# A change to a kernel

A Trainium2 kernel in Tile for eight cores. Each change is traced through the code before it is run; then its result is given, and at the end why.

## The inputs

From the reference program:

~~~python
kernel_name = 'mk_conv_seq_d2_conv_nchw256_57440d'
~~~

The reference program's inputs, by name, type and shape, before any split over the cores:

~~~text
x: bfloat16 [4, 256, 64, 64]
L0_conv_q_weight: bfloat16 [32, 256]
L0_conv_k_weight: bfloat16 [32, 256]
L0_conv_v_weight: bfloat16 [256, 256]
L0_conv_gamma: bfloat16 [1]
L1_conv_wf: bfloat16 [32, 256]
L1_conv_bf: bfloat16 [32]
L1_conv_wg: bfloat16 [32, 256]
L1_conv_bg: bfloat16 [32]
L1_conv_wh: bfloat16 [32, 256]
L1_conv_bh: bfloat16 [32]
L1_conv_wv: bfloat16 [256, 32]
L1_conv_bv: bfloat16 [256]
L1_conv_gamma: bfloat16 [1]
~~~

## The kernel

This version passes the check below.

~~~python
import concourse.bass as bass
import concourse.tile as tile
from concourse import mybir
from concourse.masks import make_identity
from concourse.libnrt import (
    PhysicalAddress,
    get_dma_mask_from_physical,
    logical_to_physical_core_id,
)
F32 = mybir.dt.float32
BF16 = mybir.dt.bfloat16
F16 = mybir.dt.float16
AF = mybir.ActivationFunctionType
OP = mybir.AluOpType
AX = mybir.AxisListType
ET = mybir.EngineType
HALF = 2048
QC = 256
NCH = HALF // QC
MS = 4096.0
PIECE = 512
def input_shard_spec():
    return {"x": (("core_a", "core_b"), None, None, None)}
def kernel(tc, ins, outs):
    nc = tc.nc
    out = outs[0].rearrange("b (t p) h w -> p b t (h w)", p=128)
    x = ins["x"].rearrange("b (t p) h w -> p (b t) (h w)", p=128)
    import contextlib
    with contextlib.ExitStack() as es:
        const = es.enter_context(tc.sbuf_pool(name="const", bufs=1))
        work = es.enter_context(tc.sbuf_pool(name="work", bufs=2))
        ppool = es.enter_context(tc.sbuf_pool(name="pp", bufs=4))
        ps_s = es.enter_context(tc.psum_pool(name="ps_s", bufs=2))
        ps_b = es.enter_context(tc.psum_pool(name="ps_b", bufs=1))
        scratch = {"tags": [0, 1, 2, 3], "n": 0}
        def bank(shape, dt, name, tag=None):
            if tag is None:
                tag = scratch["tags"][scratch["n"] % len(scratch["tags"])]
                scratch["n"] += 1
            return ps_b.tile(shape, dt, name=name, tag=f"b{tag}")
        pid = nc.sync.partition_id()
        half = pid % 2
        identb = const.tile([128, 128], BF16, name="identb")
        identh = const.tile([128, 128], F16, name="identh")
        make_identity(nc, identb[:])
        make_identity(nc, identh[:])
        xsb = const.tile([128, 2, 2 * HALF], BF16, name="xsb")
        qk_nat = const.tile([64, 256], BF16, name="qk_nat")
        fgh_nat = const.tile([96, 256], BF16, name="fgh_nat")
        wv_nat = const.tile([128, 2, 256], BF16, name="wv_nat")
        wv1_nat = const.tile([128, 2, 32], BF16, name="wv1_nat")
        nc.scalar.dma_start(out=qk_nat[0:32], in_=ins["L0_conv_q_weight"][:, :])
        nc.scalar.dma_start(out=qk_nat[32:64], in_=ins["L0_conv_k_weight"][:, :])
        nc.scalar.dma_start(
            out=wv_nat[:],
            in_=ins["L0_conv_v_weight"][:, :].rearrange("(t p) c -> p t c", p=128),
        )
        for j in range(2):
            for h, off in ((0, half * HALF), (1, (1 - half) * HALF)):
                nc.sync.dma_start(
                    out=xsb[:, :, h * HALF + j * 1024 : h * HALF + (j + 1) * 1024],
                    in_=x[:, :, bass.ds(off + j * 1024, 1024)],
                )
        for i, w in enumerate(["wf", "wg", "wh"]):
            nc.sync.dma_start(
                out=fgh_nat[32 * i : 32 * i + 32], in_=ins["L1_conv_" + w][:, :]
            )
        nc.sync.dma_start(
            out=wv1_nat[:],
            in_=ins["L1_conv_wv"][:, :].rearrange("(t p) c -> p t c", p=128),
        )
        gam0 = const.tile([128, 1], BF16, name="gam0")
        gam1 = const.tile([128, 1], BF16, name="gam1")
        nc.sync.dma_start(
            out=gam0[:], in_=ins["L0_conv_gamma"][:].unsqueeze(0).to_broadcast([128, 1])
        )
        nc.sync.dma_start(
            out=gam1[:], in_=ins["L1_conv_gamma"][:].unsqueeze(0).to_broadcast([128, 1])
        )
        bcol = const.tile([128, 4], BF16, name="bcol")
        nc.gpsimd.memset(bcol[:], 0.0)
        nc.sync.dma_start(out=bcol[0:32, 0:1], in_=ins["L1_conv_bf"][:].unsqueeze(1))
        nc.sync.dma_start(out=bcol[64:96, 0:1], in_=ins["L1_conv_bf"][:].unsqueeze(1))
        nc.sync.dma_start(out=bcol[0:32, 1:2], in_=ins["L1_conv_bg"][:].unsqueeze(1))
        nc.sync.dma_start(out=bcol[0:32, 2:3], in_=ins["L1_conv_bh"][:].unsqueeze(1))
        bv_row = const.tile([1, 256], BF16, name="bv_row")
        nc.sync.dma_start(out=bv_row[:], in_=ins["L1_conv_bv"][:].unsqueeze(0))
        gam = const.tile([128, 2], F32, name="gam")
        bias = const.tile([128, 2], F32, name="bias")
        kbias = const.tile([128, 1], F32, name="kbias")
        nc.vector.memset(kbias[:], 0.0)
        nc.vector.memset(kbias[32:33, :], MS)
        nc.vector.memset(kbias[96:97, :], MS)
        bh = const.tile([32, 1], BF16, name="bh")
        def small_vectors():
            nc.vector.tensor_copy(gam[:, 0:1], gam0[:])
            nc.vector.tensor_copy(gam[:, 1:2], gam1[:])
            nc.vector.tensor_copy(bias[:], bcol[:, 0:2])
            nc.vector.memset(bias[32:33, 1:2], MS)
            nc.vector.tensor_copy(bh[:], bcol[0:32, 2:3])
        flag_i = const.tile([1, 1], mybir.dt.int32, name="flag_i")
        ident1 = const.tile([128, 128], F32, name="ident1")
        nc.gpsimd.tensor_copy(ident1[:], identb[:])
        ones = const.tile([128, 1], BF16, name="ones")
        nc.vector.memset(ones[:], 1.0)
        wq = const.tile([128, 2, 128], BF16, name="wq")
        wk = const.tile([128, 2, 192], BF16, name="wk")
        wf = const.tile([128, 2, 128], BF16, name="wf")
        wg = const.tile([128, 2, 128], BF16, name="wg")
        wh = const.tile([128, 2, 32], BF16, name="wh")
        wvT = const.tile([128, 2, 256], BF16, name="wvT")
        wv1 = const.tile([33, 256], F16, name="wv1")
        wv1b = const.tile([32, 256], BF16, name="wv1b")
        qa = const.tile([128, HALF], F16, name="qa")
        ka = const.tile([128, HALF], F16, name="ka")
        sq = const.tile([128, 2, HALF], BF16, name="sq")
        va = const.tile([128, 32, 258], F16, name="va")
        fa = const.tile([128, HALF], F16, name="fa")
        ga = const.tile([128, HALF], F16, name="ga")
        ha = const.tile([128, 32, 34], F16, name="ha")
        y16 = const.tile([128, 2, HALF], F16, name="y16")
        mxall = const.tile([128, 16, 16], F32, name="mxall")
        mx0 = const.tile([128, 16, 16], F32, name="mx0")
        mcol = const.tile([128, NCH, 2, 2], F16, name="mcol")
        gbuf = const.tile([128, 4, 8, 2, PIECE], BF16, name="gbuf")
        for t in (wq, wk, wf, wg):
            nc.vector.memset(t[:], 0.0)
        nc.gpsimd.memset(va[:, :, 256:257], 1.0)
        nc.gpsimd.memset(ga[64:128, :], 0.0)
        nc.gpsimd.memset(ga[96:97, :], MS)
        nc.gpsimd.memset(ha[:, :, 32:34], 1.0)
        def clamp_copy(eng, dst, src):
            eng(dst, src)
        def wt_qk():
            pt = bank([128, 2, 64], BF16, "pt")
            for c in range(2):
                nc.tensor.transpose(
                    pt[:, c, :], qk_nat[:, c * 128 : c * 128 + 128], identb[0:64, 0:64]
                )
            nc.vector.tensor_copy(wq[:, :, 0:32], pt[:, :, 0:32])
            nc.vector.tensor_copy(wq[:, :, 64:96], pt[:, :, 0:32])
            nc.vector.tensor_copy(wk[:, :, 64:96], pt[:, :, 32:64])
        def wt_v():
            pt = bank([128, 2, 256], BF16, "pt")
            for c in range(2):
                for o in range(2):
                    nc.tensor.transpose(
                        pt[:, c, o * 128 : o * 128 + 128],
                        wv_nat[:, o, c * 128 : c * 128 + 128],
                        identb[:],
                    )
            nc.scalar.copy(wvT[:], pt[:])
        def wt_l1():
            pt = bank([128, 2, 96], BF16, "pt")
            for c in range(2):
                nc.tensor.transpose(
                    pt[:, c, :], fgh_nat[:, c * 128 : c * 128 + 128], identb[0:96, 0:96]
                )
            nc.vector.tensor_copy(wf[:, :, 0:32], pt[:, :, 0:32])
            nc.vector.tensor_copy(wf[:, :, 64:96], pt[:, :, 0:32])
            nc.vector.tensor_copy(wg[:, :, 0:32], pt[:, :, 32:64])
            nc.vector.tensor_copy(wh[:], pt[:, :, 64:96])
            pt = bank([32, 256], BF16, "pt")
            for c in range(2):
                nc.tensor.transpose(pt[:, c * 128 : c * 128 + 128], wv1_nat[:, c, :], identb[:])
            nc.vector.tensor_copy(wv1[0:32, :], pt[:])
            nc.vector.tensor_copy(wv1b[:], pt[:])
            pb = bank([1, 256], F32, "pb")
            nc.tensor.matmul(pb[:], bh[:], wv1b[:], start=True, stop=True)
            nc.vector.tensor_tensor(wv1[32:33, :], pb[:], bv_row[:], OP.add)
        def proj_q(j):
            js = slice(j * 512, j * 512 + 512)
            pq = ps_s.tile([128, 512], F32, name="pq", tag="s")
            for c in range(2):
                nc.tensor.matmul(pq[:], wq[:, c, :], xsb[:, c, js], start=(c == 0), stop=(c == 1))
            nc.vector.tensor_copy(qa[:, js], pq[:])
            nc.vector.tensor_tensor(sq[:, 0, js], qa[:, js], qa[:, js], OP.mult)
        def proj_k(j):
            js = slice(j * 512, j * 512 + 512)
            pk = ps_s.tile([128, 512], F32, name="pk", tag="s")
            for h in range(2):
                for c in range(2):
                    nc.tensor.matmul(
                        pk[:],
                        wk[:, c, 64:192] if h == 0 else wk[:, c, 0:128],
                        xsb[:, c, h * HALF + j * 512 : h * HALF + j * 512 + 512],
                        start=(h == 0 and c == 0), stop=(h == 1 and c == 1),
                    )
            nc.scalar.activation(ka[:, js], pk[:], AF.Identity, bias=kbias[:])
            nc.vector.tensor_tensor(sq[:, 1, js], ka[:, js], ka[:, js], OP.mult)
        vorder = [t for j in range(16) for t in (j, 16 + j)]
        def proj_v(i):
            pv = bank([128, 2, 256], F32, "pv")
            t0, t1 = vorder[2 * i], vorder[2 * i + 1]
            for k, t in enumerate((t0, t1)):
                for c in range(2):
                    nc.tensor.matmul(
                        pv[:, k, :], xsb[:, c, t * 128 : t * 128 + 128], wvT[:, c, :],
                        start=(c == 0), stop=(c == 1),
                    )
            eng = nc.vector.tensor_copy if i in (5, 8, 10, 12, 14) else nc.scalar.copy
            eng(va[:, bass.ds(t0, 2, step=16), 0:256], pv[:])
        def norms1():
            pn = bank([128, 2, 16], F32, "pn")
            pn2 = bank([128, 16], F32, "pn2")
            for t in range(16):
                ts = slice(t * 128, t * 128 + 128)
                for dst, a, r in ((pn[:, 0], 0, 0), (pn[:, 1], 1, 0), (pn2[:], 1, 64)):
                    nc.tensor.matmul(
                        dst[:, t : t + 1], sq[r : r + 32, a, ts], ones[r : r + 32, :],
                        start=True, stop=True,
                    )
            nm = work.tile([128, 3], F32, name="nm")
            nc.vector.reduce_max(nm[:, 0:2], pn[:], axis=AX.X)
            nc.vector.reduce_max(nm[:, 2:3], pn2[:], axis=AX.X)
            nc.vector.tensor_tensor(nm[:, 1:2], nm[:, 1:2], nm[:, 2:3], OP.max)
            return nm
        def norms2(nm):
            pr = bank([1, 2, 128], F32, "prn")
            for k in range(2):
                nc.tensor.transpose(pr[:, k, :], nm[:, k : k + 1], ident1[:])
            n2 = work.tile([1, 2], F32, name="n2")
            nc.vector.reduce_max(n2[:], pr[:], axis=AX.X)
            fl = work.tile([1, 1], F32, name="fl")
            nc.vector.tensor_tensor(fl[:], n2[:, 0:1], n2[:, 1:2], OP.mult)
            nc.vector.tensor_scalar(flag_i[:], fl[:], 3600.0, None, OP.is_gt)
        def max_unit(qt, kt, mx, cq, kc, n=64):
            pm = [bank([128, 2, QC], F32, "pm") for r in range(2)]
            for t in range(2):
                q0 = cq * QC + t * 128
                for r in range(2):
                    nc.tensor.matmul(
                        pm[r][:, t, :],
                        qt[64 * r : 64 * r + n, q0 : q0 + 128],
                        kt[64 * r : 64 * r + n, kc * QC : kc * QC + QC],
                        start=True, stop=True,
                    )
            for r in range(2):
                nc.vector.reduce_max(
                    mx[:, 2 * cq : 2 * cq + 2, 2 * kc + r], pm[r][:], axis=AX.X
                )
        def max_rows(qt, mx, c, lo, hi, mc):
            mm = work.tile([128, 2], F32, name="mm", tag="mm", bufs=2)
            nc.vector.reduce_max(mm[:], mx[:, 2 * c : 2 * c + 2, lo:hi], axis=AX.X)
            nc.vector.tensor_scalar(mc, mm[:], -1.0 / MS, None, OP.mult)
            for t in range(2):
                q0 = c * QC + t * 128
                for r in (32, 96):
                    nc.sync.dma_start(
                        out=qt[r : r + 1, q0 : q0 + 128].rearrange("o (p z) -> o p z", z=1),
                        in_=mc[:, t : t + 1],
                    )
        stiles, ptiles, accs = {}, {}, {}
        def S(L, c, j):
            qt, kt = ((qa, ka), (fa, ga))[L]
            s = ps_s.tile([128, 2, 2, QC], F32, name="s", tag="s")
            for jj in range(2):
                for r in range(2):
                    k0 = (2 * j + jj) * 128
                    nc.tensor.matmul(
                        s[:, r, jj, :],
                        kt[64 * r : 64 * r + 64, k0 : k0 + 128],
                        qt[64 * r : 64 * r + 64, c * QC : c * QC + QC],
                        start=True, stop=True,
                    )
            p = ppool.tile([128, 2, 2, QC], BF16, name="p", tag="p")
            nc.scalar.activation(p[:], s[:], AF.Exp)
            ptiles[L, c, j] = p
        def PV0(c, j):
            if j == 0:
                accs[0, c] = [
                    bank([128, 257], F32, f"acc{t}", 2 * (c % 2) + t) for t in range(2)
                ]
            acc, p = accs[0, c], ptiles.pop((0, c, j))
            for t in range(2):
                for r in range(2):
                    for jj in range(2):
                        nc.tensor.matmul(
                            acc[t][:],
                            p[:, r, jj, t * 128 : t * 128 + 128],
                            va[:, 16 * r + 2 * j + jj, 0:257],
                            start=(j == 0 and r == 0 and jj == 0),
                            stop=(j == 7 and r == 1 and jj == 1),
                        )
        def PV1(c, j, tag, first, last):
            if first:
                both = bank([128, 2, 64], F32, "both", tag)
                accs[1, c] = [both[:, t, 0:33] for t in range(2)] + [both]
            acc, p = accs[1, c], ptiles.pop((1, c, j))
            for t in range(2):
                for r in range(2):
                    for jj in range(2):
                        nc.tensor.matmul(
                            acc[t],
                            p[:, r, jj, t * 128 : t * 128 + 128],
                            ha[:, 16 * r + 2 * j + jj, 0:33],
                            start=(first and r == 0 and jj == 0 and t == 0),
                            stop=(last and r == 1 and jj == 1),
                            skip_group_check=True,
                        )
        def norm_out(L, c):
            acc = accs.pop((L, c))
            nv = (256, 33)[L]
            os = []
            for t in range(2):
                rc = work.tile([128, 1], F32, name="rc", tag="rc", bufs=4)
                nc.vector.reciprocal(rc[:], acc[t][:, 256 - 224 * L : 257 - 224 * L])
                o = work.tile([128, nv], F16, name=f"o{L}", tag=f"o{L}", bufs=4)
                if L == 0:
                    rg = work.tile([128, 1], F32, name="rg", tag="rg", bufs=4)
                    nc.vector.tensor_tensor(rg[:], rc[:], gam[:, 0:1], OP.mult)
                    nc.scalar.activation(o[:], acc[t][:, 0:nv], AF.Copy, scale=rg[:])
                else:
                    nc.vector.tensor_scalar(
                        o[:], acc[t][:, 0:nv], rc[:], gam[:, L : L + 1], OP.mult, OP.mult
                    )
                os.append(o)
            return os
        def y_part(c, os):
            cs = slice(c * QC, c * QC + QC)
            pT = bank([128, 2, QC], F16, "pT")
            for t in range(2):
                for h in range(2):
                    nc.tensor.transpose(
                        pT[:, h, t * 128 : t * 128 + 128],
                        os[t][:, h * 128 : h * 128 + 128], identh[:],
                    )
            nc.vector.tensor_tensor(y16[:, :, cs], pT[:], xsb[:, :, cs], OP.add)
        def fgh_part(c):
            cs = slice(c * QC, c * QC + QC)
            pf = bank([128, 2, QC], F32, "pf")
            for w, k in ((wf, 0), (wg, 1)):
                for h in range(2):
                    nc.tensor.matmul(
                        pf[:, k, :], w[:, h, :], y16[:, h, cs], start=(h == 0), stop=(h == 1)
                    )
            ph = bank([128, 2, 32], F32, "ph")
            for t in range(2):
                for h in range(2):
                    q0 = c * QC + t * 128
                    nc.tensor.matmul(
                        ph[:, t, :], y16[:, h, q0 : q0 + 128], wh[:, h, :],
                        start=(h == 0), stop=(h == 1),
                    )
            nc.scalar.activation(ga[0:64, cs], pf[0:64, 1, :], AF.Identity, bias=bias[0:64, 1:2])
            nc.scalar.activation(fa[:, cs], pf[:, 0, :], AF.Identity, bias=bias[:, 0:1])
            nc.vector.tensor_copy(ha[:, 2 * c : 2 * c + 2, 0:32], ph[:])
        order = es.enter_context(
            tc.manual_schedule(engines={ET.PE, ET.Activation, ET.DVE})
        )
        wt_qk()
        wt_v()
        for j in (0, 1):
            proj_q(j)
        for j in (0, 1):
            proj_k(j)
        for j in (2, 3):
            proj_q(j)
        for i in range(4):
            proj_v(i)
        for j in (2, 3):
            proj_k(j)
        for i in range(4, 7):
            proj_v(i)
        nm = norms1()
        for i in range(7, 10):
            proj_v(i)
        norms2(nm)
        for i in range(10, 16):
            proj_v(i)
        small_vectors()
        wt_l1()
        unsafe = nc.values_load(flag_i[:])
        with tc.If(unsafe > 0):
            for c in range(NCH):
                for kc in range(NCH):
                    max_unit(qa, ka, mx0, c, kc)
                max_rows(qa, mx0, c, 0, 16, mcol[:, c, 0, :])
        with tc.collective(
            replica_groups=[list(range(8))], shared_outs=[ga[:], ha[:], gbuf[:]], sems=12
        ) as cc:
            xs, outsem = cc.sems[0:8], cc.sems[8:12]
            def exchange(i):
                gs = slice(i * QC, i * QC + QC)
                for arm in tc.SwitchCoreId([ET.Pool], n=128):
                    me = arm.pa
                    to = PhysicalAddress.from_phys(me.phys ^ 1)
                    mask = get_dma_mask_from_physical(me.phys, me.phys ^ 1)
                    kw = dict(
                        remote_sem=xs[i], pid=to.pnc, routing_id=to.rid, dma_engine_mask=mask
                    )
                    cc.remote_dma(ga[64:96, gs], ga[0:32, gs], **kw)
                    cc.remote_dma(
                        ha[:, 16 + 2 * i : 18 + 2 * i, :].rearrange("p a b -> p (a b)"),
                        ha[:, 2 * i : 2 * i + 2, :].rearrange("p a b -> p (a b)"),
                        **kw,
                    )
                cc.wait_inc(xs[i], 32, acquire=[ga[64:96, gs], ha[:, 16 + 2 * i : 18 + 2 * i, :]])
            now = {"pe": 0.0, "dve": 0.0}
            small = [0]
            def cost(pe, dve):
                now["pe"] += pe
                if dve:
                    now["dve"] = max(now["dve"], now["pe"]) + dve
            def x0_part(os, tag):
                px = bank([33, QC], F16, "px", tag)
                for t in range(2):
                    nc.tensor.transpose(px[:, t * 128 : t * 128 + 128], os[t][:], identh[:])
                x0 = work.tile([33, QC], F16, name="x0", tag="x0")
                nc.vector.tensor_copy(x0[:], px[:])
                return x0
            ots = {}
            def out_part(c, x0, tag):
                i = c // 2
                whole = i in ots
                if not whole:
                    ots[i] = work.tile([128, 2, PIECE], BF16, name="ot", tag="ot", bufs=4)
                ot = ots[i]
                po = bank([128, 2, QC], F32, "po", tag)
                for h in range(2):
                    nc.tensor.matmul(
                        po[:, h, :], wv1[:, h * 128 : h * 128 + 128], x0[:], start=True, stop=True
                    )
                o0 = (c % 2) * QC
                nc.vector.tensor_tensor(
                    ot[:, :, o0 : o0 + QC], po[:], y16[:, :, c * QC : c * QC + QC], OP.add
                )
                if not whole:
                    return
                nc.sync.dma_start(out=out[:, 0, :, i * PIECE : i * PIECE + PIECE], in_=ot[:])
                for arm in tc.SwitchCoreId([ET.Pool], n=256):
                    lg, node = arm.logical, arm.node_id_4
                    root = logical_to_physical_core_id(lg - lg % 8, node)
                    if lg % 8 == 0:
                        inc = 0
                        for r in range(1, 8):
                            src = logical_to_physical_core_id(lg + r, node)
                            inc += get_dma_mask_from_physical(src, root).bit_count()
                        cc.wait_inc(outsem[i], inc, acquire=[gbuf[:, i]])
                        for r in range(1, 8):
                            n0 = (r % 2) * HALF + i * PIECE
                            nc.gpsimd.dma_start(
                                out=out[:, r // 2, :, n0 : n0 + PIECE], in_=gbuf[:, i, r]
                            )
                    else:
                        to = PhysicalAddress.from_phys(root)
                        cc.remote_dma(
                            gbuf[:, i, lg % 8].rearrange("p a b -> p (a b)"),
                            ot[:].rearrange("p a b -> p (a b)"),
                            remote_sem=outsem[i],
                            pid=to.pnc, routing_id=to.rid,
                            dma_engine_mask=get_dma_mask_from_physical(arm.pa.phys, root),
                        )
            early = [0, 1]
            segs = [(0, "A"), (1, "A"), (2, "F"), (0, "B"), (3, "F"), (1, "B")]
            segs += [(c, "F") for c in range(4, NCH)]
            keys = {"A": range(NCH - 1), "B": range(NCH - 1, NCH), "F": range(NCH)}
            steps = [(0, c, c, "F", j, j == 0, j == 7) for c in range(NCH) for j in range(8)]
            first = {}
            for i, (c, ph) in enumerate(segs):
                first[i] = len(steps)
                for j in keys[ph]:
                    steps.append((1, i, c, ph, j, j == keys[ph][0], j == keys[ph][-1]))
            N0 = 8 * NCH
            def rows(c, ph):
                ks = keys[ph]
                max_rows(
                    fa, mxall, c, 2 * ks[0], 2 * ks[-1] + 2, mcol[:, c, int(ph == "B"), :]
                )
                cost(0, 0.35)
            saved, wts = {}, {}
            def weights(c):
                d = work.tile([128, 2], F32, name="d", tag="d")
                e = work.tile([128, 2, 2], F32, name="e", tag="e")
                w = const.tile([128, 2, 2], F32, name=f"w{c}")
                nc.vector.tensor_tensor(d[:], mcol[:, c, 0, :], mcol[:, c, 1, :], OP.subtract)
                for k, sc in ((0, -MS), (1, MS)):
                    nc.vector.tensor_scalar(e[:, k, :], d[:], sc, 0.0, OP.mult, OP.min)
                cost(0, 0.3)
                wts[c] = w
                return lambda: nc.scalar.activation(w[:], e[:], AF.Exp)
            def prescale(c):
                for t in range(2):
                    nc.vector.tensor_scalar(
                        saved[c][:, t, :], saved[c][:, t, :], wts[c][:, 0, t : t + 1], None, OP.mult
                    )
                cost(0, 0.25)
            def save(c):
                both = accs.pop((1, c))[2]
                saved[c] = const.tile([128, 2, 33], F32, name=f"saved{c}")
                nc.vector.tensor_copy(saved[c][:], both[:, :, 0:33])
                cost(0, 0.2)
            def merge(c):
                acc = accs.pop((1, c))
                os = []
                for t in range(2):
                    u = work.tile([128, 33], F32, name="u", tag="u", bufs=4)
                    nc.vector.scalar_tensor_tensor(
                        u[:], acc[t], wts[c][:, 1, t : t + 1], saved[c][:, t, :], OP.mult, OP.add
                    )
                    rc = work.tile([128, 1], F32, name="rc", tag="rc", bufs=4)
                    nc.vector.reciprocal(rc[:], u[:, 32:33])
                    o = work.tile([128, 33], F16, name="o1", tag="o1", bufs=4)
                    nc.vector.tensor_scalar(o[:], u[:], rc[:], gam[:, 1:2], OP.mult, OP.mult)
                    os.append(o)
                cost(0, 0.9)
                return os
            later = []
            def rows_b(c, k):
                rows(c, "B")
                act = weights(c)
                later.append((k + 2, act))
                later.append((k + 4, lambda: prescale(c)))
            fill = []
            for i, (c, ph) in enumerate(segs):
                due = first[i] - 7
                for kc in keys[ph]:
                    start = 8 * (max(c, kc) + 1) + (3 if kc < c else 6)
                    def unit(k, c=c, kc=kc, n=32 if ph == "B" else 64):
                        max_unit(fa, ga, mxall, c, kc, n)
                        cost(0.27, 1.2)
                    fill.append([start, due, unit, False])
                if ph == "B":
                    after = first[segs.index((c, "A"))] + len(keys["A"]) - 2
                    fill.append([after, due, lambda k, c=c: rows_b(c, k), i])
                else:
                    fill.append([0, due, lambda k, c=c, ph=ph: rows(c, ph), i])
                for f in fill:
                    if f[3] is False:
                        f[3] = (i,)
            for n in range(len(fill) - 2, -1, -1):
                fill[n][1] = min(fill[n][1], fill[n + 1][1] - 1)
            def place(f, k):
                fill.remove(f)
                f[2](k)
            def place_fill(k, must):
                ok = []
                for f in fill:
                    waits = not isinstance(f[3], tuple) and any(g[3] == (f[3],) for g in fill)
                    if f[0] <= k and not waits:
                        ok.append(f)
                if ok and (now["dve"] <= now["pe"] + (0.3 if k < N0 else 0.5) or ok[0][1] <= k):
                    place(ok[0], k)
            def finish(i):
                print("DBG finish", i, len([f for f in fill if f[3] in (i, (i,))]), len(fill), now)
                for f in [f for f in fill if f[3] in (i, (i,))]:
                    place(f, first[i])
            def scores(k):
                if k < len(steps):
                    L, i, c, ph, j, fst, lst = steps[k]
                    if L == 1 and fst:
                        finish(i)
                    S(L, c, j)
            scores(0)
            scores(1)
            for k, (L, i, c, ph, j, fst, lst) in enumerate(steps):
                start = now["pe"]
                if L == 0:
                    scratch["tags"] = [2 - 2 * (c % 2), 3 - 2 * (c % 2)]
                    PV0(c, j)
                    scores(k + 2)
                    cost(1.33, 0)
                else:
                    small[0] = (i + 1) % 2
                    scratch["tags"] = [2, 3]
                    scores(k + 2)
                    PV1(c, j, i % 2, fst, lst)
                    cost(0.6, 0)
                due = [e for e in later if e[0] <= k]
                for e in due:
                    later.remove(e)
                    e[1]()
                if not (L == 0 and j == 0):
                    place_fill(k, False)
                if L == 1:
                    now["pe"] = max(now["pe"], start + 0.93)
                if not lst:
                    continue
                if L == 0:
                    os = norm_out(0, c)
                    cost(0, 0.5)
                    def y_step(c=c, os=os):
                        y_part(c, os)
                        cost(0.53, 0.35)
                    def f_step(c=c):
                        fgh_part(c)
                        exchange(c)
                        cost(0.6, 0.2)
                    later += [(k + 2, y_step), (k + 3, f_step)]
                elif ph == "A":
                    save(c)
                else:
                    os = merge(c) if ph == "B" else norm_out(1, c)
                    cost(0, 0.9 if ph == "F" else 0)
                    def x_step(c=c, os=os, k=k):
                        x0 = x0_part(os, small[0])
                        cost(0.15, 0.3)
                        def o_step():
                            out_part(c, x0, small[0])
                            cost(0.3, 0.65)
                        later.append((k + 6, o_step))
                    later.append((k + 3, x_step))
            while later:
                later.pop(0)[1]()
~~~

## The check

Each version is built for the chip and then run in the instruction-level simulator with its race detector on. The run must end, and the outputs must be finite and agree with the reference within bounds. A version can fail by a data race, a semaphore race, a deadlock, NaN or inf, wrong values, a read of memory that it has not written, or a refusal by the build. The simulator fills memory that was never written with NaN and refuses most reads of bytes that still belong to an earlier tile. Tile gives a tile its slot at its first write; tiles of one tag take their slots in the order in which the code first writes them, while other ready work may be reordered; a deadlock over slots is found when the kernel is built.

## Change 1, to the kernel above

~~~diff
--- before.py
+++ after.py
@@ -119,8 +119,8 @@
         ga = const.tile([128, HALF], F16, name="ga")
         ha = const.tile([128, 32, 34], F16, name="ha")
         y16 = const.tile([128, 2, HALF], F16, name="y16")
-        mxall = const.tile([128, 16, 16], F32, name="mxall")
-        mx0 = const.tile([128, 16, 16], F32, name="mx0")
+        mxall = const.tile([128, 16, 17], F32, name="mxall")
+        mx0 = const.tile([128, 16, 8], F32, name="mx0")
         mcol = const.tile([128, NCH, 2, 2], F16, name="mcol")
         gbuf = const.tile([128, 4, 8, 2, PIECE], BF16, name="gbuf")
         for t in (wq, wk, wf, wg):
@@ -198,7 +198,7 @@
                         pv[:, k, :], xsb[:, c, t * 128 : t * 128 + 128], wvT[:, c, :],
                         start=(c == 0), stop=(c == 1),
                     )
-            eng = nc.vector.tensor_copy if i in (5, 8, 10, 12, 14) else nc.scalar.copy
+            eng = nc.vector.tensor_copy if i > 5 else nc.scalar.copy
             eng(va[:, bass.ds(t0, 2, step=16), 0:256], pv[:])
         def norms1():
             pn = bank([128, 2, 16], F32, "pn")
@@ -356,26 +356,33 @@
             proj_k(j)
         for j in (2, 3):
             proj_q(j)
-        for i in range(4):
-            proj_v(i)
+        proj_v(0)
+        proj_v(1)
         for j in (2, 3):
             proj_k(j)
-        for i in range(4, 7):
-            proj_v(i)
+        proj_v(2)
+        proj_v(3)
         nm = norms1()
-        for i in range(7, 10):
-            proj_v(i)
+        proj_v(4)
+        proj_v(5)
         norms2(nm)
-        for i in range(10, 16):
-            proj_v(i)
-        small_vectors()
-        wt_l1()
         unsafe = nc.values_load(flag_i[:])
         with tc.If(unsafe > 0):
-            for c in range(NCH):
-                for kc in range(NCH):
-                    max_unit(qa, ka, mx0, c, kc)
-                max_rows(qa, mx0, c, 0, 16, mcol[:, c, 0, :])
+            for t in range(16):
+                for jk in range(4):
+                    for r in range(2):
+                        pm = bank([128, 512], F32, "pm")
+                        nc.tensor.matmul(
+                            pm[:],
+                            qa[64 * r : 64 * r + 64, t * 128 : t * 128 + 128],
+                            ka[64 * r : 64 * r + 64, jk * 512 : jk * 512 + 512],
+                            start=True, stop=True,
+                        )
+                        nc.vector.reduce_max(
+                            mx0[:, t, 2 * jk + r : 2 * jk + r + 1], pm[:], axis=AX.X
+                        )
+                if t % 2:
+                    max_rows(qa, mx0, t // 2, 0, 8, mcol[:, t // 2, 0, :])
         with tc.collective(
             replica_groups=[list(range(8))], shared_outs=[ga[:], ha[:], gbuf[:]], sems=12
         ) as cc:
@@ -462,12 +469,42 @@
                 for j in keys[ph]:
                     steps.append((1, i, c, ph, j, j == keys[ph][0], j == keys[ph][-1]))
             N0 = 8 * NCH
+            runs = {}
             def rows(c, ph):
                 ks = keys[ph]
-                max_rows(
-                    fa, mxall, c, 2 * ks[0], 2 * ks[-1] + 2, mcol[:, c, int(ph == "B"), :]
-                )
+                hi = 2 * ks[-1] + 2
+                if c in runs:
+                    assert ph == "F"
+                    nc.vector.reduce_max(mxall[:, 2 * c : 2 * c + 2, 16], runs[c][:], axis=AX.X)
+                    hi = 17
+                    cost(0, 0.6)
+                max_rows(fa, mxall, c, 2 * ks[0], hi, mcol[:, c, int(ph == "B"), :])
                 cost(0, 0.35)
+            def copied_unit(k, c, kc):
+                m = ps_s.tile([128, 2, 2, QC], F32, name="s", tag="s")
+                for t in range(2):
+                    q0 = c * QC + t * 128
+                    for r in range(2):
+                        nc.tensor.matmul(
+                            m[:, r, t, :],
+                            fa[64 * r : 64 * r + 64, q0 : q0 + 128],
+                            ga[64 * r : 64 * r + 64, kc * QC : kc * QC + QC],
+                            start=True, stop=True,
+                        )
+                sb = work.tile([128, 2, 2, QC], BF16, name="sb", tag="sb", bufs=3)
+                nc.scalar.copy(sb[:], m[:])
+                cost(0.27, 0)
+                def fold():
+                    if c not in runs:
+                        runs[c] = const.tile([128, 2, QC], BF16, name=f"run{c}")
+                        nc.vector.tensor_tensor(runs[c][:], sb[:, 0], sb[:, 1], OP.max)
+                        cost(0, 0.34)
+                        return
+                    h = work.tile([128, 2, QC], BF16, name="h", tag="h", bufs=2)
+                    nc.vector.tensor_tensor(h[:], sb[:, 0], sb[:, 1], OP.max)
+                    nc.vector.tensor_tensor(runs[c][:], runs[c][:], h[:], OP.max)
+                    cost(0, 0.67)
+                later.append((k + 2, fold))
             saved, wts = {}, {}
             def weights(c):
                 d = work.tile([128, 2], F32, name="d", tag="d")
@@ -519,7 +556,7 @@
                     def unit(k, c=c, kc=kc, n=32 if ph == "B" else 64):
                         max_unit(fa, ga, mxall, c, kc, n)
                         cost(0.27, 1.2)
-                    fill.append([start, due, unit, False])
+                    fill.append([start, due, unit, False, (c, kc)])
                 if ph == "B":
                     after = first[segs.index((c, "A"))] + len(keys["A"]) - 2
                     fill.append([after, due, lambda k, c=c: rows_b(c, k), i])
@@ -541,6 +578,13 @@
                         ok.append(f)
                 if ok and (now["dve"] <= now["pe"] + (0.3 if k < N0 else 0.5) or ok[0][1] <= k):
                     place(ok[0], k)
+                    ok = ok[1:]
+                extra = [f for f in ok if len(f) == 5 and f[4][0] not in early]
+                if k < N0 - 2 and k % 2 and len(ok) > 1 and extra:
+                    old = [f for f in extra if f[4][0] in runs]
+                    f = (old or extra[-1:])[0]
+                    fill.remove(f)
+                    copied_unit(k, *f[4])
             def finish(i):
                 print("DBG finish", i, len([f for f in fill if f[3] in (i, (i,))]), len(fill), now)
                 for f in [f for f in fill if f[3] in (i, (i,))]:
@@ -566,6 +610,12 @@
                     scores(k + 2)
                     PV1(c, j, i % 2, fst, lst)
                     cost(0.6, 0)
+                if k < 5:
+                    proj_v(6 + 2 * k)
+                    proj_v(7 + 2 * k)
+                elif k == 5:
+                    small_vectors()
+                    wt_l1()
                 due = [e for e in later if e[0] <= k]
                 for e in due:
                     later.remove(e)
~~~

### Trace

1. The diff in order.
   - `mxall` grows to `[128, 16, 17]`. `mx0` shrinks to `[128, 16, 8]`.
   - `proj_v` evacuates on the vector engine for `i > 5`.
   - `proj_v` calls are split: 0 to 5 before the `If`, 6 to 15 inside the step loop. `small_vectors` and `wt_l1` move to `k == 5`.
   - The `If` body uses 512-wide matmuls in one-bank tiles and writes `mx0[:, t, 2 * jk + r]`.
   - `rows` may reduce `runs[c]` into column 16 and read up to 17.
   - `copied_unit` is new: a tile of tag `s`, new tags `sb` and `h`, tiles `run{c}`, and a fold in `later`.
   - `fill` unit entries gain `(c, kc)`. `place_fill` may send one extra unit to `copied_unit`.

2. Are the `va` tiles in place before `PV0` reads them? `vorder` gives `proj_v(i)` the tiles `i` and `16 + i`. `PV0(0, j)` reads tiles `2j`, `2j+1`, `16+2j`, `17+2j`, so it needs calls `2j` and `2j+1`. Calls 0 to 5 cover j = 0, 1, 2. After k = 0 come 6 and 7, needed at j = 3. After k = 4 come 14 and 15, needed at j = 7. Every read follows its writer.

3. Do the moved banks collide with open accumulators? At c = 0, `scratch["tags"]` is `[2, 3]`, and the accumulators hold tags 0 and 1. `proj_v` and the three tiles of `wt_l1` rotate over b2 and b3, each emptied by a copy or add placed before the next use. No slot cycle arises there.

4. Are the late constants early enough? `gam` is first read by `norm_out(0, 0)` at k = 7. `bias`, `wf`, `wg` and `wh` are first read by `f_step` at k = 10. `wv1` is read in layer 1. All are written at k = 5, so this closes.

5. The `If` body: t = 0, jk = 0 writes columns 0 and 1; jk = 3 writes 6 and 7. At t = 1 `max_rows(qa, mx0, 0, 0, 8, ...)` reads rows 0 and 1, columns 0 to 7, all written. At t = 15 it reads rows 14 and 15, likewise. Each output is 512 fp32, which is 2 KiB, one bank as the Trainium skill's PSUM page demands. The row DMAs into `qa` follow the matmuls on those same query columns.

6. Can `copied_unit` jam the `s` slots? A tile `[128, 2, 2, 256]` fp32 is 4 KiB, two banks, the size of the score tile. At step k, `scores(k + 2)` has been issued; `m` takes the slot of the tile of step k+1, whose `Exp` precedes on the activation queue. `nc.scalar.copy` then frees `m`. Its writes to SBUF in bf16 are legal. No cycle.

7. `sb` has 3 slots. A copy happens only on odd k, and its fold is due at k + 2, run before the `place_fill` of that step. At most two are alive. The added SBUF is about 6 KiB for `sb`, 2 KiB for `h` and at most 6 KiB for `run2` to `run7`. The large tiles (`gbuf` 64 KiB, `xsb` 16, `va` about 16, four 4 KiB rows, `sq` 8, `y16` 8, `p` 8, `ot` 8) leave wide room under about 208 KiB.

8. Who now writes `mxall`? The only writers are `max_unit`, at `mx[:, 2 * cq : 2 * cq + 2, 2 * kc + r]`, and the new `mxall[:, 2 * c : 2 * c + 2, 16]`. The memset loop covers `(wq, wk, wf, wg)` only. `copied_unit` writes `m`, `sb`, `h` and `runs[c]`, never `mxall`. So a copied pair `(c, kc)` leaves columns `2kc` and `2kc+1` of rows `2c`, `2c+1` unwritten.

9. Does a reader touch those columns? For c in `runs`, `hi = 17` and the call is `max_rows(fa, mxall, c, 2 * ks[0], hi, ...)`. With `F`, `ks[0]` is 0, so `reduce_max` reads `mx[:, 2 * c : 2 * c + 2, 0:17]`: every column from 0, the copied ones included. Column 16 adds the folded maximum but does not replace the holes.

10. Is `copied_unit` reached at all? Units of c = 3 with kc = 0, 1, 2 have start `8 * 4 + 3 = 35`. At k = 35, j = 3, so `place_fill(35, False)` runs. None of the three could be placed before 35, and no `finish` has run for that segment, since the first `finish` is called with layer 1 at step index 64. So `ok` holds at least these three. The first branch removes at most one, leaving at least two. `35 < N0 - 2 = 62`, 35 is odd, `len(ok) > 1`, and `extra` contains c = 3 units, which is not in `early`. The branch fires whatever the cost clock says.

11. Which unit goes? If no fold has run, `extra[-1:]` picks the last ready unit. For `(3, 2)` the untouched columns are 4 and 5 of rows 6 and 7. If an earlier c = 2 unit was copied, a hole lies in rows 4 and 5 instead. Any selected unit has c from 2 to 7, whose segment is `F`. It is removed from `fill`, so `max_unit` never visits it later.

12. Could `rows(c)` run before the fold, taking the other path? With c not yet in `runs`, `hi` is 16 and the same holes are read. Both paths meet unwritten bytes.

13. What follows from the read? The bytes hold the NaN fill. `max_rows` scales the result into `mcol` and sends it to rows 32 and 96 of `fa`. The first event is the read itself, by the vector engine, of never-written SBUF.

14. Weighing: the moved projections, slots, banks and space close. The hole in `mxall` is met on every run, fixed when the Python loop builds the program, and no race or deadlock was found ahead of it. The forecast is a read of memory never written.

Verdict before the run: it reads memory that it has not written, or goes out of bounds (chance of passing: 4 in 100).

### Result

The version read memory that it had not written, or went out of bounds.

~~~text
concourse.bass_interp.WorkerFailure: Worker process crashed during simulation: 1 (exit code 1), 5 (exit code 1), 6 (exit code 1)
Worker 1 raised RuntimeError: Attempt to read data for sbuf tensor mxall_177 (id: 40) accessed memory that's partially uninitialized
(The other workers' errors are in this exception's `raised`, and on stderr.)
~~~

## Trying a fix

Steps 8 and 9 found it: `mxall_177` is the tile `mxall`, and its "partially uninitialized" read is the reduction over columns 0 to 16. The skipped columns need a neutral value. One early memset far below any score covers whichever pairs are copied; a zero could exceed the true maximum.

~~~diff
--- before.py
+++ after.py
@@ -126,4 +126,5 @@
         for t in (wq, wk, wf, wg):
             nc.vector.memset(t[:], 0.0)
+        nc.vector.memset(mxall[:], -1.0e30)
         nc.gpsimd.memset(va[:, :, 256:257], 1.0)
         nc.gpsimd.memset(ga[64:128, :], 0.0)
~~~

Every byte of `mxall` is written before use, and -1.0e30 never wins, since each row also holds real maxima. Copies end by k = 61 and folds by 63, while the kc = 7 units of `F` segments start at 70, so `rows` sees every fold. No tile or space is added. The remaining risk is a fault hidden until now in the bf16 maxima, which round slightly, or in the moved projections. Chance of passing: 90 in 100.

The patched version passed the check.

The pass confirms that the holes in `mxall` were the fault and that no second one lay behind them in the simulator; the patched version was not run on a chip. The patch cures the fault and keeps every diverted unit. It costs one vector write of 272 fp32 per partition, and gives up the check's power to catch a column missed by mistake.

## Why change 1 failed

A reduction may cover only elements that something has written, and a unit moved to another buffer leaves its old elements inside the range. `fill.remove(f)` before `copied_unit(k, *f[4])` takes the pair away from `max_unit`, the only writer of its two columns. In the kernel before the change every pair went through `max_unit`, so every column that a read covered was written before it.

A chip could give wrong values: by the code, whatever SBUF held there enters the row maximum, and a large leftover shifts the exponent wrongly (not run).

The trace in hindsight. Steps 8 to 11 decided it and hold. Step 12 is false: "The same holes are read" with `hi` at 16. A segment that was copied from has its last copy by k = 61 and its last fold by k = 63, while its `kc` = 7 unit starts at 70 and its `rows` waits for that, and no `finish` of such a segment comes before k = 76. So `c` is in `runs` by then; a segment absent from `runs` lost no unit, and its 16 columns are all written. The first result settles the read itself; the patched version's pass bears out steps 2 to 7 for the simulator, step 5 only so far as the run entered the `If`.

To carry over. When a change diverts some work units from a writer to another buffer, check whether the later reduction still covers the diverted units' old columns, and whether anything fills them with a value neutral to that reduction.
